# A change to a kernel

A Trainium2 kernel in Tile. Each change is traced through the code before it is run; then its result is given, and at the end why.

## The inputs

From the reference program:

~~~python
kernel_name = 'mk_metaformer_d2_conv_nchw256_4e482f'
~~~

The reference program's inputs, by name, type and shape:

~~~text
x: float32 [4, 256, 64, 64]
L0_conv_w_off: float32 [27, 256, 3, 3]
L0_conv_b_off: float32 [27]
L0_conv_w_conv: float32 [256, 256, 3, 3]
L0_ffn_U_i: float32 [256, 256]
L0_ffn_V_i: float32 [256, 256]
L0_ffn_b_i: float32 [256]
L0_ffn_U_f: float32 [256, 256]
L0_ffn_V_f: float32 [256, 256]
L0_ffn_b_f: float32 [256]
L0_ffn_U_c: float32 [256, 256]
L0_ffn_V_c: float32 [256, 256]
L0_ffn_b_c: float32 [256]
L0_ffn_U_o: float32 [256, 256]
L0_ffn_V_o: float32 [256, 256]
L0_ffn_b_o: float32 [256]
L1_conv_w: float32 [256, 3]
L1_conv_gamma: float32 [256]
L1_conv_beta: float32 [256]
L1_conv_running_mean: float32 [256]
L1_conv_running_var: float32 [256]
L1_ffn_U_i: float32 [256, 256]
L1_ffn_V_i: float32 [256, 256]
L1_ffn_b_i: float32 [256]
L1_ffn_U_f: float32 [256, 256]
L1_ffn_V_f: float32 [256, 256]
L1_ffn_b_f: float32 [256]
L1_ffn_U_c: float32 [256, 256]
L1_ffn_V_c: float32 [256, 256]
L1_ffn_b_c: float32 [256]
L1_ffn_U_o: float32 [256, 256]
L1_ffn_V_o: float32 [256, 256]
L1_ffn_b_o: float32 [256]
~~~

## The kernel

This version passes the check below. Parts that the changes do not touch are left out, as marked.

~~~python
from contextlib import ExitStack
import numpy as np
import concourse.bass as bass
import concourse.tile as tile
from concourse import bass_isa, mybir
from concourse._compat import with_exitstack
from concourse.bass import ds
from concourse.masks import make_identity
F32 = mybir.dt.float32
I32 = mybir.dt.int32
BF16 = mybir.dt.bfloat16
AF = mybir.ActivationFunctionType
# ... lines 13 to 16 left out
P = 128
B, C, H, W = 4, 256, 64, 64
T = H * W
NC = C // P
K = 9
NOM = 27
R = H // 2
NTILE = 2 * W
BLOCK = 3 * NOM
OC = 8
NB = 8
RING = 40
TX, TY = W + 1, H + 2
NENT = TX * TY
WARM = 16
FIRST = 4
# ... lines 33 to 43 left out
def norm_of(nc, pool, st, eps, width=None):
# ... lines 45 to 60 left out
def prepare(tc, pools, const, wts_, x_in, table, errands):
    after = pools["after"]
    nc = Ordered(tc.nc, after)
    ident, from_above, from_below = const
    woff, bias, grid = wts_
    vp, ps_tr, ps_ac, ps_ms, ps_a, ps_b, sm, cm_p, yp = (
        pools[n] for n in ("v", "tr", "acc", "misc", "ga", "gb", "small", "cm", "y")
# ... lines 68 to 91 left out
    def taps(zp, b0, nb, c, xt, first, last):
        lo, hi = max(c - 1, b0), min(c + 2, b0 + nb)
        for e in range(2):
            for k in range(NC):
                nc.tensor.matmul(
# ... lines 97 to 101 left out
                    skip_group_check=True,
                )
    def offsets(p, z):
        o, half = divmod(p, OC)
        if half == 0:
            om[o] = ps_tr.tile([P, 2, OC, NOM], F32, name="om", tag="tr")
        for e in range(2):
            for ky in range(3):
                nc.tensor.matmul(
# ... lines 111 to 115 left out
                    skip_group_check=True,
# ... lines 117 to 160 left out
    N = len(groups)
    blocks = [(max(c - 1, 0), min(c + n + 1, W)) for c, n in groups]
# ... lines 163 to 179 left out
    sts, norms = {}, {}
# ... lines 181 to 185 left out
            st = sm.tile([P, 20, 6], F32, name="st", tag="sth")
            sts[gs[-1]] = st, []
        st, of = sts[gs[-1]]
# ... lines 189 to 200 left out
    def to_table(g):
        c, n = groups[g]
        lo, hi = int(g == 0), n + more[g]
        for e, engine in enumerate((nc.sync if g < N - 3 else nc.gpsimd, nc.gpsimd)):
# ... lines 205 to 208 left out
            elif at[g] == 1:
                last = groups[g - 1][1] + more[g - 1]
# ... lines 211 to 213 left out
            for i in range(B):
                rows = tabs[i, :, 1 + e : 1 + H : 2].rearrange("x y c -> y x c")
                own = columns(e, g, lo - 1, hi)[i * R : (i + 1) * R]
                both = bass.AP(own.tensor, own.offset, [own.ap[0], [C, hi - lo], [1, 2 * C]])
                engine.dma_start(rows[:, c + lo : c + hi], both)
    kept = {}
    def summed(g, zp):
# ... lines 221 to 224 left out
        known = [(blocks[g - 1], kept.pop(g - 1))] if g else []
        if g == N - 1:
            known.append(((split - 2, split), early))
        for (lo, hi), x in known:
# ... lines 229 to 278 left out
    banks = {}
    for g, (c, n) in enumerate(groups):
        ps = (ps_ac, ps_ac) if g % 2 == 0 else (ps_a, ps_b)
        tags = ("acc", "acc") if g % 2 == 0 else ("ga", "gb")
        banks[g] = [p.tile([P, 6 * BLOCK], F32, name=f"z{t}", tag=t) for p, t in zip(ps, tags)]
        b0, b1 = blocks[g]
        for j in range(n):
# ... lines 286 to 290 left out
            taps(banks[g], b0, b1 - b0, c + j, now, j == 0, j == n - 1)
            if j == 0:
                if g:
                    summed(g - 1, banks.pop(g - 1))
                stats(g + 3)
            if j == 1 and g > 1:
                offsets(blocks[g - 1][0], kept[g - 1])
        if g + 1 < N:
            to_table(g + 1)
        while there < N and old[there] <= g - 2:
# ... lines 301 to 304 left out
        if g > 2 and errands:
            errands.pop(0)(nc.sync)
        for o in [*om] if g > 1 and blocks[g - 1][0] % OC else []:
            samples(o, om.pop(o))
    summed(N - 1, banks.pop(N - 1))
    offsets(blocks[N - 1][0], kept[N - 1])
    for o in [*om]:
        samples(o, om.pop(o))
    assert not errands
    return plan
class InOrder:
    def __init__(self, tc):
        self.tc, self.last = tc, {}
    def __call__(self, ins):
        i = ins.ins
        if i.engine in self.last:
            self.tc.add_manual_dep(
                i,
                self.last[i.engine],
# ... lines 324 to 326 left out
        self.last[i.engine] = i.name
# ... lines 328 to 344 left out
def lstm_weights(nc, pool, U, V, bias, tag="", errands=None, space=None):
    do = (lambda fetch: fetch(nc.sync)) if errands is None else errands.append
    if space is None:
        Us = pool.tile([P, NC, 3, C], F32, name=f"Us{tag}")
        Vs = pool.tile([P, NC, 3, C], F32, name=f"Vs{tag}")
    else:
        Us, Vs = (
            space[:, i * NC * 3 * C : (i + 1) * NC * 3 * C].rearrange("p (k g c) -> p k g c", k=NC, g=3)
            for i in range(2)
        )
    bs = pool.tile([P, 3, NC], F32, name=f"bs{tag}")
    for g in range(3):
        for w, a in ((Us, U), (Vs, V)):
            do(lambda queue, g=g, w=w, a=a: queue.dma_start(w[:, :, g, :], a[g].rearrange("(k p) m -> p k m", p=P)))
        def fetch(queue, g=g):
            with nc.allow_non_contiguous_dma(reason="256 numbers"):
                queue.dma_start(bs[:, g, :], bias[g].rearrange("(m p) -> p m", p=P))
        do(fetch)
    return Us, Vs, bs
GATES = (2, 0, 1)
SHARED = ((2, 0), (1,))
def project(nc, G, Us, x, shared=SHARED):
    for gs in shared:
        for g in gs:
            for m in range(NC):
                for k in range(NC):
                    nc.tensor.matmul(
                        G[g][:, m],
# ... lines 373 to 376 left out
                        skip_group_check=True,
                    )
def project_two(nc, G, Us, x, half):
    todo = [(g, m, k) for g in GATES for m in range(NC) for k in range(NC)]
    for g, m, k in todo[half * len(todo) // 2 : (half + 1) * len(todo) // 2]:
        out = G[g][:, m]
        if len(x.shape) > 4:
            out = out.rearrange("p n (b i) -> p n b i", i=x.shape[4])
        nc.tensor.matmul(
# ... lines 386 to 390 left out
            skip_group_check=True,
        )
def recur(nc, G, Vs, h, shared=SHARED):
    for gs in shared:
        for g in gs:
            for m in range(NC):
                for k in range(NC):
                    nc.tensor.matmul(
                        G[g][:, m],
                        Vs[:, k, g, m * P : (m + 1) * P],
# ... lines 401 to 403 left out
                        skip_group_check=True,
                    )
def update(nc, pool, shape, G, bs, h, cell, out):
    tg = pool.tile(shape, F32, name="tg", tag="tg")
    ti = pool.tile(shape, F32, name="ti", tag="ti")
    to = pool.tile(shape, F32, name="to", tag="to")
    hc = pool.tile(shape, F32, name="hc", tag="hc")
    th = pool.tile(shape, F32, name="th", tag="th")
    nc.vector.tensor_mul(hc, h, cell)
    for t, g, f in ((tg, 2, AF.Tanh), (ti, 0, AF.Sigmoid)):
        for m in range(NC):
            nc.scalar.activation(t[:, m], G[g][:, m], f, bias=bs[:, g, m : m + 1])
    nc.vector.tensor_mul(tg, tg, ti)
    nc.vector.tensor_add(cell, hc, tg)
    for m in range(NC):
# ... lines 419 to 424 stand in the diff
def shift(nc, to, guess):
    to, guess = segments(to), segments(guess)
    nc.vector.memset(to[:, :, :, 0:1], 0.0)
    nc.vector.tensor_copy(to[:, :, :, 1:R], guess[:, :, :, 0 : R - 1])
class Spare:
    def __init__(self):
        self.todo = {}
    def give(self, engine, slot, us, do, room=lambda: True, urgent=False, soon=False):
        left = self.todo.setdefault(engine, [])
        at = 0 if urgent else sum(t[4] for t in left) if soon else len(left)
        left.insert(at, (slot, us, do, room, urgent or soon))
    def run(self, engine, slot, us, late=6, more=0.0):
        left = self.todo.get(engine, [])
# ... lines 438 to 449 left out
def sample_and_recur(
    tc, pools, const, wconv, x_in, table, plan, x1, x2, weights, cnt, gate, fetches, errands
):
    nc = Ordered(tc.nc, pools["after"])
    ident = const[0]
    Us, Vs, bs = weights
    vp, ps_tr, ps_ac, ps_ms, ps_a, ps_b, sm, st, cm_p, yp = (
        pools[n] for n in ("v", "tr", "acc", "misc", "ga", "gb", "small", "state", "cm", "y")
    )
    ring, squares = pools["ring"], pools["squares"]
    SQUARES = squares.shape[1] // 4
    shape = [P, NC, P]
    spare = Spare()
    give = spare.give
    PAIRS = NTILE * K // 2
    START = 26 - 9 * FIRST // 2
    SAMPLED = range(FIRST, FIRST + NTILE)
    STEPS = len(ORDER)
# ... lines 468 to 472 left out
    def gather(n):
        r = rounds[n] = {"units": [], "sq": [], "w": [], "v": []}
        for i in range(2):
# ... lines 476 to 480 left out
            sq = squares[:, 4 * k : 4 * k + 4].rearrange("p n c -> p (n c)")
# ... lines 482 to 490 left out
    def scale(n):
        r = rounds[n]
        for i in range(2):
            v = vp.tile([P, C], F32, name="v", tag="v", bufs=6)
            nc.scalar.activation(v, r["sq"][i][:, 0:C], AF.Copy, scale=r["w"][i][0])
            r["v"].append(v)
    def combine(n):
        r = rounds[n]
        for q in range(1, 4):
            for v, sq, w in zip(r["v"], r["sq"], r["w"]):
                nc.vector.scalar_tensor_tensor(v, sq[:, q * C : (q + 1) * C], w[q], v, ALU.mult, ALU.add)
    def turn(n):
        r = rounds[n]
        r["tr"] = ps_tr.tile([P, 2, NC, P], F32, name="tr", tag="tr")
        for i in range(2):
            for k in range(NC):
                nc.tensor.transpose(r["tr"][:, i, k], r["v"][i][:, k * P : (k + 1) * P], ident)
    def copy(n):
        r = rounds[n]
        r["vt"] = vp.tile([P, 2, NC, P], F32, name="vt", tag="vt", bufs=3)
        nc.scalar.copy(r["vt"], r["tr"])
    acc = {}
    def convolve(n, slot):
        r = rounds.pop(n)
        for i, (q, kk) in enumerate(r["units"]):
# ... lines 516 to 518 left out
            for k in range(NC):
                nc.tensor.matmul(
                    acc[p][:, j],
                    r["vt"][:, i, k],
                    wconv[:, k, kk, :],
                    start=((j, kk, k) == (0, 0, 0)),
                    stop=(kk == K - 1 and k == NC - 1),
                    skip_group_check=True,
# ... lines 527 to 529 left out
    through = set(range(FIRST))
# ... lines 531 to 534 left out
    sts = {}
    def stat(b):
        if b not in sts:
            sts[b] = [
                sm.tile([P, 2 * NB], F32, name=n, tag=f"{n}b", bufs=4) for n in ("su", "nm", "ss")
            ]
        return sts[b]
    def plus(x, a, b, j):
        su = stat(b)[0]
        nc.vector.scalar_tensor_tensor(x, x, 1.0, a, ALU.mult, ALU.add, accum_out=su[:, j : j + 1])
    def spread(n, k, b, j, slot):
        su, nm, ss = stat(b)
        nc.scalar.activation(nm[:, j : j + k], su[:, j : j + k], AF.Copy, scale=-1.0 / C)
        for i in range(k):
            c = slice(j + i, j + i + 1)
            sq = sm.tile([P, C], F32, name="sq", tag="sqb", bufs=1)
            nc.scalar.activation(sq, place(n + i)[:, 0], AF.Square, bias=nm[:, c], accum_out=ss[:, c])
        left[b].update(range(j, j + k))
        if b < NTILE // NB - 3:
            parts = (0, 2, 4, 6, 2 * NB if b >= 4 else NB)
        elif b < NTILE // NB:
            parts = (0, 2, 4, 6, NB, 2 * NB)
        elif b == NTILE // NB:
            parts = (0, 2, FIRST, NB, NB + NB // 2, 2 * NB)
        elif b == NTILE // NB + 1:
            parts = (NB, NB + NB // 2, 2 * NB)
        else:
            parts = range(NB, 2 * NB + 1, {STEPS // NB + 1: 2, STEPS // NB: 4}.get(b, NB))
        for lo, hi in zip(parts, parts[1:]):
# ... lines 564 to 578 left out
    def norms(b, lo, hi, slot):
# ... lines 580 to 615 left out
        def last(slot):
# ... lines 617 to 671 left out
        cms[n] = cm_p.tile([P, 2, NC, P], F32, name="cm", tag="cm")
# ... lines 673 to 722 left out
        (y, _), (both, _) = result(n, slot), result(0, slot)
# ... lines 724 to 734 left out
    state = {}
    def begin():
        state["cell"] = st.tile(shape, F32, name="cell", tag="cell")
        state["cguess"] = st.tile(shape, F32, name="cguess", tag="cguess")
        state["hguess"] = st.tile(shape, F32, name="hguess", tag="hguess")
        state["h"] = st.tile(shape, F32, name="h", tag="h", bufs=3)
        state["hc"] = st.tile(shape, F32, name="hc", tag="hc")
# ... lines 742 to 744 left out
    G = {}
    def project_part(n, gs):
        cm = cms[n - n % 2][:, n % 2]
# ... lines 748 to 752 left out
        else:
            at, tag = (ps_tr, "tr") if other else (ps_b, "gb")
            G[n][gs[0]] = at.tile([P, NC, P], F32, name="gb", tag=tag)
# ... lines 756 to 759 left out
    def gates_of(n, gs):
        for g, f in gs:
            name = {2: "tg", 0: "ti", 1: "to"}[g]
            state[name] = st.tile(shape, F32, name=name, tag=name)
            for m in range(NC):
                nc.scalar.activation(state[name][:, m], G[n][g][:, m], f, bias=bs[:, g, m : m + 1])
    def added(n, slot):
        h = state.pop(("h", n))
        taken["ms"] += 1
        ht = ps_ms.tile([P, C], F32, name="ht", tag="ms")
        for k in range(NC):
            nc.tensor.transpose(ht[:, k * P : (k + 1) * P], h[:, k], ident)
        def add(slot):
            b, j = divmod(n, NB)
            plus(place(n)[:, 0], ht, b + 2, NB + j)
            taken["ms"] -= 1
            if n % 2:
                nc.sync.dma_start(x2[:, ORDER[n] - 1 : ORDER[n] + 1], place(n - 1, 2))
            if n >= LAST:
                spread(n, 1, b + 2, NB + j, slot)
            else:
                give("ACT", slot + 1, 0.9, lambda s: spread(n, 1, b + 2, NB + j, s))
        give("DVE", slot + 1, 0.48, add, urgent=n >= LAST)
    def core(s, engine):
        us = 0.0
        for n in sorted({max(0, (2 * (s - START - d)) // 9 + e) for d in range(5) for e in (0, 1)}):
# ... lines 786 to 803 left out
            if engine == "ACT":
# ... lines 805 to 807 left out
                if at == 2:
                    gates_of(n, ((1, AF.Sigmoid),))
                    state["th"] = st.tile(shape, F32, name="th", tag="th")
                    nc.scalar.activation(state["th"], state["c"], AF.Tanh)
                    us += 0.9
            if engine == "DVE":
                if at == 1:
                    nc.vector.tensor_mul(state["tg"], state["tg"], state["ti"])
                    nc.vector.tensor_add(state["c"], state["hc"], state["tg"])
                    us += 0.86
                if at == 2:
                    h = state["hguess"] if n == WARM - 1 else st.tile(shape, F32, name="h", tag="h", bufs=3)
                    nc.vector.tensor_mul(h, state["to"], state["th"])
                    if n >= WARM:
                        state["h", n] = h
                    if n == WARM - 1:
                        h = st.tile(shape, F32, name="h", tag="h", bufs=3)
                        shift(nc, h, state["hguess"])
                        shift(nc, state["cell"], state["cguess"])
                        state["c"] = state["cell"]
                    state["h"] = h
                    if n + 1 < STEPS:
                        state["hc"] = st.tile(shape, F32, name="hc", tag="hc")
                        nc.vector.tensor_mul(state["hc"], h, state["c"])
# ... lines 832 to 837 left out
    def fill(engine, s, us):
        if s < PAIRS + 4:
            spare.run(engine, s, BESIDE[engine] - us)
        elif s > step_slot(STEPS - 1) + 3:
            spare.run(engine, s, 9.0)
        else:
            n = max(n for n in range(STEPS) if step_slot(n) <= s)
            most = ALONE if s < step_slot(LAST) else END if s < step_slot(STEPS - 1) else LASTLY
            spare.run(engine, s, most[engine][s - step_slot(n)], 1000, 9.0 if s < PAIRS + 16 else 0.0)
# ... lines 847 to 849 left out
    for p in range(2):
        fetch(FIRST // 2 + p, nc.scalar)
    s = 0
    while s <= step_slot(STEPS) or not spare.empty():
        if s % 9 == 0 and s // 9 + 2 + FIRST // 2 <= STEPS // 2 - 1:
            p = s // 9 + 2 + FIRST // 2
            fetch(p)
            if 2 * p not in SAMPLED:
                b, q = divmod(2 * p, NB)
                give(
# ... lines 860 to 862 left out
                    lambda slot, b=b, q=q // 2: normed(b, q, *normal[b - NTILE // NB], slot),
                    room("xn", 2),
                )
        if s > PAIRS + 16 and errands:
            errands.pop(0)(nc.sync)
        if 0 <= s - 2 < PAIRS:
            copy(s - 2)
# ... lines 870 to 877 left out
        if fetches:
            fetches.pop(0)(nc.scalar)
# ... lines 880 to 891 left out
    held = ((state["cell"], state["cguess"]), (state["h"], state["hguess"]))
    apart = [differences(nc.gpsimd, st, i, pair) for i, pair in enumerate(held)]
    return early, lambda: count_held(nc, st, cnt, apart)
def differences(engine, st, i, pair):
    d = st.tile([P, NC, P], F32, name="dif", tag=("hc", "tg")[i])
# ... lines 897 to 899 left out
def count_held(nc, st, cnt, apart):
    for i, d in enumerate(apart):
        ok = st.tile([P, NC, P], F32, name="ok", tag="th")
        nc.vector.tensor_scalar(
# ... lines 904 to 907 left out
            ALU.is_le,
            ALU.add,
            accum_out=cnt[:, i : i + 1],
        )
def gated_lstm(tc, pools, const, weights, src, dst, cnt, gate):
    nc = Ordered(tc.nc, pools["after"])
    ident = const[0]
    Us, Vs, bs = weights
    rs_y, low_y, (pg, gb), early = gate
    st, cm_p, sm, ps_ms, yp, vp = (pools[n] for n in ("state", "cm", "small", "misc", "y", "v"))
    shape = [P, NC, P]
    ring = pools["ring"][:, 0 : 4 * NB].rearrange("p (b j) c -> p b j c", b=4)
    assert len(ORDER) % RING == 3 * NB and WARM == 2 * NB
    hx = pools["ring"][:, 4 * NB : 5 * NB]
    SQ = 32
    through_dram = {n: pools["dram"].tile([4, P, 2, C], F32, name=f"{n}d") for n in "xh"}
    N, NBATCH = len(ORDER), len(ORDER) // NB
    def load(b):
        if b < NBATCH:
            t0 = ORDER[b * NB]
            nc.sync.dma_start(ring[:, (b + 1) % 4], src[:, t0 : t0 + NB])
    def store(b, lo=0, hi=NB):
        t0 = ORDER[b * NB]
        nc.sync.dma_start(dst[:, t0 + lo : t0 + hi], ring[:, (b + 1) % 4, lo:hi])
    sts, normal, turned, cms, styles = {}, {}, {}, {}, {}
    def gated(b, j):
        if b >= NBATCH:
# ... lines 935 to 941 stand in the diff
        elif (b, j) in styles:
            d = styles.pop((b, j))
        else:
            d = yp.tile([P, C], F32, name="d", tag="y")
# ... lines 946 to 960 stand in the diff
                lo, _ = part(b, j)
                normalize(nc, xn[:, i], ring[:, (b + 1) % 4, j], *normal[b, lo], j - lo)
            turned[b, p] = xn
    def squares(out, x):
        nc.vector.transpose(
            out.rearrange("p (a k i) -> p a k i", k=NC, i=SQ), x.rearrange("p k (a i) -> p a k i", i=SQ)
        )
    def across(queue, name, slot, out, x):
        d = through_dram[name][slot % 4]
        queue.dma_start(d, x)
        to = d.rearrange("(b j) n (a q) -> a j n b q", b=P // SQ, a=P // SQ)
# ... lines 972 to 977 stand in the diff
            for i in range(2):
                squares(sq[:, i], xn[:, i].rearrange("p (k q) -> p k q", k=NC))
            cm = cm_p.tile([P, 2, C], F32, name="cm", tag="cm")
            across(nc.sync, "x", b * NB // 2 + p, cm, sq)
            cms[b, p] = cm.rearrange("p n (b k i) -> p n k b i", k=NC, i=SQ)
        elif b < NBATCH:
            xn = turned.pop((b, p))
            pt = ps_ms.tile([P, 2, NC, P], F32, name="xt", tag="ys")
            for i in range(2):
                for k in range(NC):
                    nc.tensor.transpose(pt[:, i, k], xn[:, i, k * P : (k + 1) * P], ident)
            turned[b, p] = pt
    def keep(b, p):
# ... lines 991 to 997 stand in the diff
        b, p = n // NB, n % NB // 2
        if half == 0:
            one = ("ga", "gb")[n // 2 % 2]
            banks[n] = {
# ... lines 1002 to 1007 stand in the diff
    def gates_at(n):
        return {g: bank[:, :, n % 2] for g, bank in banks[n - n % 2].items()}
    cell = st.tile(shape, F32, name="cell", tag="cell")
    cguess = st.tile(shape, F32, name="cguess", tag="cguess")
    hguess = st.tile(shape, F32, name="hguess", tag="hguess")
    hc = st.tile(shape, F32, name="hc", tag="hc")
    nc.gpsimd.memset(cguess, 0.0)
    nc.gpsimd.memset(hc, 0.0)
    for b in range(2, 4):
# ... lines 1017 to 1021 left out
    c, last = cguess, None
    for j in range(FIRST, FIRST + 4):
        gated(0, j)
    norms(0, FIRST)
    ready(0, FIRST // 2)
    norm(0, FIRST // 2 + 1)
    project_half(FIRST, 0)
    turn(0, FIRST // 2 + 1)
    project_half(FIRST, 1)
    keep(0, FIRST // 2 + 1)
    for j in range(NB // 2):
# ... lines 1033 to 1050 stand in the diff
        nc.vector.tensor_add(x, x, hx[:, j].rearrange("p (b k i) -> p k b i", k=NC, i=SQ))
        if j % 4 == 3:
            store(b, j - 3, j + 1)
        if j == NB - 1:
            load(b + 4)
    def tiles(b, lo, n):
        for j in range(lo, lo + n):
            gated(b, j)
    def style(b, lo, n):
        for j in range(lo, lo + n):
            d = styles[b, j] = early[ORDER[FIRST + (b * NB + j - FIRST) % (2 * NB - FIRST)]]
# ... lines 1062 to 1081 left out
    def spare(b, j):
        for which, *of in AT_FIRST.get(b * NB + j, ()):
            which(*of)
        if b < 2:
            return
        late = int(b == 2)
        if j == 0 and not late:
            norms(b + 1)
        if 1 + late <= j <= 4 + late:
            norm(b + 1, j - 1 - late)
        if 2 + late <= j <= 5 + late:
            turn(b + 1, j - 2 - late)
            keep(b + 1, j - 2 - late)
# ... lines 1095 to 1103 stand in the diff
        out = hguess if n == WARM - 1 else st.tile(shape, F32, name="h", tag="h", bufs=3)
        for t, g, f in ((tg, 2, AF.Tanh), (ti, 0, AF.Sigmoid), (to, 1, AF.Sigmoid)):
            for m in range(NC):
# ... lines 1107 to 1113 stand in the diff
            h = st.tile(shape, F32, name="h", tag="h", bufs=3)
            shift(nc, h, hguess)
            shift(nc, cell, cguess)
            c = cell
        if n + 1 < N:
# ... lines 1119 to 1124 stand in the diff
                store(last[0], 0, NB // 2)
        if len(adds) > 3 or adds and b == NBATCH - 1:
            add(*adds.pop(0))
        if j == NB - 1 and b < 2:
# ... lines 1129 to 1134 stand in the diff
    count_held(nc, st, cnt, [differences(nc.vector, st, i, x) for i, x in enumerate(((cell, cguess), (h, hguess)))])
class Gate:
    def __init__(self, tc, pools, const, params):
        self.tc, self.pools, self.const, self.params = tc, pools, const, params
        kp = pools["keep"]
        self.low = kp.tile([P, NTILE], F32, name="glow", tag="glow")
        self.rs = kp.tile([P, NTILE], F32, name="grs", tag="grs")
        self.mx = kp.tile([P, 2, C], F32, name="gmx", tag="gmx")
        self.lanes = kp.tile([P, 2, 2, C], F32, name="lanes", tag="lanes")
        self.pq = None
        self.own = kp.tile([P, B], F32, name="own", tag="own")
    def scaled(self, nc, gamma, rvar):
        nc.vector.tensor_scalar(rvar, rvar, 1e-5, None, ALU.add)
        ws, scale, rmean, beta = self.params
        nc.vector.tensor_mul(scale, gamma, inv_sqrt(nc, self.pools["small"], rvar, NC))
        for k in range(NC):
            nc.vector.tensor_scalar(ws[:, k], ws[:, k], scale[:, k : k + 1], None, ALU.mult)
        nc.vector.tensor_mul(rmean, rmean, scale)
        nc.vector.tensor_sub(beta, beta, rmean)
    def begin(self):
# ... lines 1155 to 1157 left out
        ident = self.const[0]
        nc.vector.tensor_reduce(self.own, ident.rearrange("p (i r) -> p i r", i=B), AX.X, ALU.add)
    def add(self, nc, x, tiles, sums):
        new = self.pq is None
        if new:
            self.pq = self.pools["misc"].tile([P, 2, NC, B], F32, name="pq", tag="ys")
        for q in sums:
            for k in range(NC):
                for i in tiles:
                    nc.tensor.matmul(
                        self.pq[:, q, k],
                        x[:, q, i, k * P : (k + 1) * P],
                        self.own,
                        start=(new and q + k + i == 0),
                        stop=(len(tiles) == 1 and q + k == 2),
                        skip_group_check=True,
                    )
    def gates(self, early, meanwhile):
        nc = Ordered(self.tc.nc, self.pools["after"])
        ident = self.const[0]
        sm, ps_ms, wk = (self.pools[n] for n in ("small", "misc", "median"))
        space = self.pools["squares"].rearrange("p n c -> p (n c)")
        ws, scale, rmean, beta = self.params
        NU = NC * 3
# ... lines 1182 to 1184 left out
        steps = wk.tile([P, B - 1, NU], BF16, name="steps", tag="steps")
        nc.gpsimd.memset(ones, 1.0)
        nc.gpsimd.memset(less, -1.0)
        for j in range(NU):
            nc.gpsimd.memset(steps[:, :, j : j + 1], float(j))
# ... lines 1190 to 1196 left out
        for k in range(NC):
            nc.tensor.transpose(pm[:, k], mx[:, k * P : (k + 1) * P], ident)
# ... lines 1199 to 1203 left out
        nc.vector.tensor_scalar(me, pq[:, 0].rearrange("p k i -> p i k"), 1.0 / T, None, ALU.mult)
        va = wk.tile([P, B * NC], F32, name="va", tag="va")
        va3 = va.rearrange("p (i k) -> p i k", i=B)
        nc.vector.scalar_tensor_tensor(va3, me, float(T), me, ALU.mult, ALU.mult)
        nc.vector.tensor_sub(va3, pq[:, 1].rearrange("p k i -> p i k"), va3)
        nc.vector.tensor_scalar(va, va, 1.0 / (T - 1.0), 1e-30, ALU.mult, ALU.max)
        r = inv_sqrt(nc, sm, va, B * NC)
        nc.vector.tensor_mul(u[:, :, :, 2], va3, r.rearrange("p (i k) -> p i k", i=B))
        uf = u.rearrange("p i k s -> p i (k s)")
        columns = u.rearrange("p i k s -> p (i k s)")
        ub = space[:, 0 : B * P * NU].rearrange("p (g n) -> p g n", n=4 * P)
        banks = [(at, self.pools[at]) for at in ("acc", "acc", "tr", "tr", "ga", "gb")]
        own = []
        for g, (tag, ps) in enumerate(banks):
            bank = ps.tile([P, 4 * P], F32, name=f"u{tag}", tag=tag)
            for n in range(4):
                c = 4 * g + n
                nc.tensor.transpose(
                    bank[:, n * P : (n + 1) * P], columns[:, c : c + 1].to_broadcast([P, P]), ident
                )
            if g == 1:
                nc.vector.tensor_copy(ub[:, g], bank)
# ... lines 1226 to 1232 stand in the diff
        net = wk.tile([P, NU], F32, name="net", tag="net")
        both = wk.tile([P, NU], F32, name="both", tag="both")
        cols = self.pools["ga"].tile([P, 4 * P], F32, name="cols", tag="ga")[:, 0 : IN_ROWS * NU]
        nc.tensor.matmul(cols, ones, steps, start=True, stop=False, skip_group_check=True)
        for i in range(IN_ROWS):
            each_ub = space[:, i * P * NU : (i + 1) * P * NU]
            for j in range(NU):
                cmp = self.pools["cm"].tile([P, 2, NC, P], F32, name="cmp", tag="cm")
                cmp = cmp.rearrange("p a k q -> p (a k q)").bitcast(BF16)[:, 0 : (NU - j) * P]
                nc.vector.tensor_scalar(
                    cmp, each_ub[:, j * P :], uf[:, i, j : j + 1], None, ALU.is_le, ALU.add, accum_out=le[:, i, j : j + 1]
                )
                for k in range(j + 1, NU):
                    at = i * NU + k
                    nc.tensor.matmul(
                        cols[:, at : at + 1],
                        cmp[:, (k - j) * P : (k - j + 1) * P],
                        less,
                        start=False,
# ... lines 1252 to 1262 stand in the diff
        nc.tensor.matmul(idle[:, 0, 0:2], ident, le[:, 0, 0:2], start=True, stop=True)
        def turn_over(n):
            for _ in range(n):
# ... lines 1266 to 1272 stand in the diff
            nc.vector.tensor_scalar(here[:, n], le, float(place), BIG, ALU.is_le, ALU.mult)
        nc.vector.scalar_tensor_tensor(
            here, here, -1.0, uf.unsqueeze(1).to_broadcast([P, 2, B, NU]), ALU.mult, ALU.subtract
        )
        nc.vector.tensor_reduce(pick, here, AX.X, ALU.max)
        mid = wk.tile([P, 2, B], F32, name="mid", tag="mid")
        nc.gpsimd.partition_all_reduce(
            mid.rearrange("p n i -> p (n i)"), pick.rearrange("p n i -> p (n i)"), P, bass_isa.ReduceOp.max
        )
        med = wk.tile([P, B], F32, name="med", tag="med")
        nc.vector.tensor_add(med, mid[:, 0], mid[:, 1])
        e = wk.tile([P, B, NU], F32, name="e", tag="e")
        e3 = wk.tile([P, B, NU], F32, name="e3", tag="e3")
        nc.vector.scalar_tensor_tensor(
            e, med.unsqueeze(2).to_broadcast([P, B, NU]), 0.5, uf, ALU.mult, ALU.add
# ... lines 1288 to 1290 left out
        nc.vector.tensor_mul(e3, e3, each(ws.rearrange("p k s -> p (k s)"), NU))
        z = wk.tile([P, B, NC], F32, name="z", tag="z")
        nc.vector.tensor_reduce(z, e3.rearrange("p i (k s) -> p i k s", k=NC), AX.X, ALU.add)
# ... lines 1294 to 1296 left out
        for k in range(NC):
            nc.scalar.activation(
                G2[:, k].rearrange("p (i r) -> p i r", i=B), z[:, :, k : k + 1].to_broadcast([P, B, R]), AF.Sigmoid
            )
            nc.tensor.transpose(pg[:, k * P : (k + 1) * P], G2[:, k], ident)
        turn_over(10)
        gb = self.pools["keep"].tile([P, C], F32, name="gb", tag="gb")
        nc.scalar.copy(gb, pg)
        return self.rs, self.low, (pg, gb), early
def rstd(nc, out, var, eps):
    nc.scalar.activation(out, var, AF.Sqrt, bias=eps)
# ... lines 1308 to 1311 left out
def over_chunks(ap):
    a = ap.unsqueeze(1)
    return a.to_broadcast([a.shape[0], NC, *a.shape[2:]])
def project_all(nc, G, Us, x):
    for g in GATES:
        for m in range(NC):
            for k in range(NC):
                nc.tensor.matmul(
                    G[g][:, m],
# ... lines 1321 to 1324 left out
                    skip_group_check=True,
                )
def recur_all(nc, G, Vs, h):
    for g in GATES:
        for m in range(NC):
            for k in range(NC):
                nc.tensor.matmul(
                    G[g][:, m],
                    Vs[:, k, g, m * P : (m + 1) * P],
# ... lines 1334 to 1336 left out
                    skip_group_check=True,
                )
def lstm_in_order(tc, X, const, U, V, bias):
    nc = tc.nc
    _, mean_w, _, eps5 = const
    shape = [P, NC, B]
    with ExitStack() as ctx:
        wp = ctx.enter_context(tc.tile_pool(name="ow", bufs=1))
        wk = ctx.enter_context(tc.tile_pool(name="ok", bufs=2))
        st = ctx.enter_context(tc.tile_pool(name="os", bufs=3))
        ps_g = ctx.enter_context(tc.tile_pool(name="op_g", bufs=1, space=PSUM))
        ps_s = ctx.enter_context(tc.tile_pool(name="op_s", bufs=2, space=PSUM))
        Us, Vs, bs = lstm_weights(nc, wp, U, V, bias)
        hist = wp.tile([P, NC, B, W + 1], F32, name="hist")
        cell = wp.tile(shape, F32, name="ocell")
        nc.vector.memset(hist[:, :, :, W : W + 1], 0.0)
        nc.vector.memset(cell, 0.0)
        X5 = X.rearrange("p k b (x y) -> p k b x y", y=H)
        with tc.For_i(0, H, 1) as i:
# ... lines 1356 to 1368 left out
            G = [ps_g.tile([P, NC, B, W], F32, name=f"oG{g}") for g in range(3)]
            project_all(nc, G, Us, d)
            nc.vector.tensor_copy(hist[:, :, :, 0:1], hist[:, :, :, W : W + 1])
            for t in range(W):
                recur_all(nc, [g[:, :, :, t] for g in G], Vs, hist[:, :, :, t])
                update(nc, st, shape, [g[:, :, :, t] for g in G], bs, hist[:, :, :, t], cell, hist[:, :, :, t + 1])
# ... lines 1375 to 1377 left out
def channel_gate(tc, X, const, w, gamma, beta, mean, var):
    nc = tc.nc
    _, mean_w, eps6, eps5 = const
    NB = 512
    NU = NC * 3
    BIG = 3.0e38
    with ExitStack() as ctx:
        wp = ctx.enter_context(tc.tile_pool(name="gw", bufs=1))
        dram = ctx.enter_context(tc.tile_pool(name="gd", bufs=2, space=DRAM))
        yp = ctx.enter_context(tc.tile_pool(name="gy", bufs=1))
        wk = ctx.enter_context(tc.tile_pool(name="gk", bufs=2))
        ps = ctx.enter_context(tc.tile_pool(name="gp", bufs=4, space=PSUM))
# ... lines 1390 to 1399 left out
        for b in range(B):
# ... lines 1401 to 1425 left out
            uf = u.rearrange("p k s -> p (k s)")
            nc.sync.dma_start(ud, uf)
            ub = wk.tile([P, P * NU], F32, name="ub", tag="ub")
            nc.sync.dma_start(ub, ud.rearrange("(a p) s -> a (p s)", a=1).to_broadcast([P, P * NU]))
            lt = wk.tile([P, NU], F32, name="lt", tag="lt")
            le = wk.tile([P, NU], F32, name="le", tag="le")
            cmp = wk.tile([P, P * NU], F32, name="cmp", tag="cmp")
            for j in range(NU):
                nc.vector.tensor_scalar(cmp, ub, uf[:, j : j + 1], None, ALU.is_lt, ALU.add, accum_out=lt[:, j : j + 1])
                nc.vector.tensor_scalar(cmp, ub, uf[:, j : j + 1], None, ALU.is_le, ALU.add, accum_out=le[:, j : j + 1])
            pick = wk.tile([P, 2], F32, name="pick", tag="pick")
            for i, place in enumerate((P * NU // 2 - 1, P * NU // 2)):
                here = wk.tile([P, NU], F32, name="here", tag="here")
                cand = wk.tile([P, NU], F32, name="cand", tag="cand")
                nc.vector.tensor_scalar(here, lt, float(place), None, ALU.is_le)
                nc.vector.scalar_tensor_tensor(here, le, float(place), here, ALU.is_gt, ALU.mult)
                nc.vector.tensor_mul(cand, uf, here)
                nc.vector.tensor_scalar(here, here, 1.0, BIG, ALU.subtract, ALU.mult)
# ... lines 1444 to 1448 left out
            nc.vector.tensor_scalar(med, mid[:, 0:1], mid[:, 1:2], 0.5, ALU.add, ALU.mult)
# ... lines 1450 to 1456 left out
            nc.vector.tensor_reduce(z, e3, AX.X, ALU.add)
# ... lines 1458 to 1461 left out
            nc.scalar.activation(gate, z, AF.Sigmoid)
            for k in range(NC):
                x = X[:, k, b, 0:T]
                nc.vector.scalar_tensor_tensor(x, y[:, k, :], gate[:, k : k + 1], x, ALU.mult, ALU.add)
def in_order(tc, x1, out, ffn, gate):
    nc = tc.nc
    with ExitStack() as ctx:
        cp = ctx.enter_context(tc.tile_pool(name="oc", bufs=1))
        X = cp.tile([P, NC, B, T], F32, name="X")
        ident = cp.tile([P, P], F32, name="oident")
        make_identity(nc, ident)
# ... lines 1473 to 1478 left out
        const = (ident, mean_w, eps6, eps5)
        def each_tile():
            for t in range(NTILE):
                e, x = divmod(t, W)
                yield t, [X[:, :, im, x * H + e : (x + 1) * H : 2] for im in range(B)]
        with ExitStack() as ctx2:
            tp = ctx2.enter_context(tc.tile_pool(name="oin", bufs=2))
            ps = ctx2.enter_context(tc.tile_pool(name="oin_p", bufs=2, space=PSUM))
            for t, cols in each_tile():
# ... lines 1488 to 1490 left out
                for k in range(NC):
                    nc.tensor.transpose(pt[:, k], a[:, k * P : (k + 1) * P], ident)
# ... lines 1493 to 1497 left out
        with ExitStack() as ctx2:
            tp = ctx2.enter_context(tc.tile_pool(name="oout", bufs=2))
            ps = ctx2.enter_context(tc.tile_pool(name="oout_p", bufs=2, space=PSUM))
            for t, cols in each_tile():
# ... lines 1502 to 1505 left out
                for k in range(NC):
                    nc.tensor.transpose(pt[:, k * P : (k + 1) * P], c[:, k], ident)
# ... lines 1508 to 1511 left out
def metaformer_kernel(ctx: ExitStack, tc: tile.TileContext, a: dict, out: bass.AP):
    nc = tc.nc
    fp = ctx.enter_context(tc.tile_pool(name="flag", bufs=1))
    dr = ctx.enter_context(tc.tile_pool(name="dram", bufs=1, space=DRAM))
    cnt = fp.tile([P, 2, 2], F32, name="cnt")
    x1 = dr.tile([P, NTILE, C], F32, name="x1d")
    x2 = dr.tile([P, NTILE, C], F32, name="x2d")
    ffn = [[[a[f"L{layer}_ffn_{kind}_{g}"] for g in "ioc"] for kind in "UVb"] for layer in range(2)]
    gate = [a[f"L1_conv_{n}"] for n in ("w", "gamma", "beta", "running_mean", "running_var")]
    with ExitStack() as main:
        def pool(name, bufs, space=None):
            kw = {} if space is None else {"space": space}
            return main.enter_context(tc.tile_pool(name=name, bufs=bufs, **kw))
        cp = pool("const", 1)
        pools = {
            "v": pool("v", 4),
            "small": pool("small", 2),
            "state": pool("state", 1),
            "cm": pool("cm", 6),
# ... lines 1531 to 1540 left out
        ident = cp.tile([P, P], F32, name="ident")
        pools["identity"] = a["ident"]
        from_above, from_below = (cp.tile([P, P], F32, name=n) for n in ("from_above", "from_below"))
        const = (ident, from_above, from_below)
        pools["ring"] = cp.tile([P, RING, C], F32, name="ring")
        pools["squares"] = cp.tile([P, RING, C], F32, name="squares")
        pools["numbers"] = lambda table: table.rearrange("e (c a) -> (e c) a", a=1)
        pools["after"] = InOrder(tc)
        woff = cp.tile([P, NC, K * NOM], F32, name="woff")
        pools["w_off"] = a["w_off"].rearrange("(n p) k o -> p n (k o)", p=P)
        bias = cp.tile([P, NOM], F32, name="bias")
        pools["b_off"] = a["b_off"].rearrange("(a o) -> a o", a=1).to_broadcast([P, NOM])
# ... lines 1553 to 1558 stand in the diff
            lstm_weights(nc, cp, *ffn[n], tag=n, errands=errands[n], space=pools["plan"] if n else None)
            for n in range(2)
        ]
        ws = cp.tile([P, NC, 3], F32, name="ws")
        gamma, beta, rmean, rvar = vec = [
            cp.tile([P, NC], F32, name=name) for name in ("gamma", "beta", "rmean", "rvar")
        ]
        scale = cp.tile([P, NC], F32, name="scale")
        gt = Gate(tc, pools, const, (ws, scale, rmean, beta))
        gt.raw = gamma, rvar
# ... lines 1569 to 1573 left out
        plan = prepare(
# ... lines 1575 to 1577 left out
            (woff, bias, (a["grid"], a["first"])),
            a["x"],
            table,
            [lambda queue: queue.dma_start(wconv, w_conv), lambda queue: gt.begin(), gate_weights],
        )
        early, held = sample_and_recur(
            tc, pools, const, wconv, a["x"], table, plan, x1, x2, weights[0], cnt[:, 0], gt, *errands
        )
        gated_lstm(tc, pools, const, weights[1], x2, out, cnt[:, 1], gt.gates(early, held))
    held = fp.tile([P, 1], F32, name="held")
    nc.vector.tensor_reduce(held, cnt.rearrange("p l i -> p (l i)"), AX.X, ALU.add)
# ... lines 1589 to 1605 left out
def tiles_of(x):
    return np.ascontiguousarray(x.reshape(B, W, R, 2, C).transpose(0, 2, 3, 1, 4)).reshape(P, NTILE, C)
def from_tiles(r):
    return r.reshape(B, R, 2, W, C).transpose(0, 3, 1, 2, 4).reshape(B, W, H, C)
def kernel(**inputs):
# ... lines 1611 to 1618 left out
    w = host.pop("L0_conv_w_off").reshape(NOM, C, K)[om][:, :, taps.reshape(3, 3)[::-1].reshape(K)]
    host["w_off"] = np.ascontiguousarray(w.transpose(1, 2, 0))
    host["b_off"] = np.ascontiguousarray(host.pop("L0_conv_b_off")[om])
    w = host.pop("L0_conv_w_conv").reshape(C, C, K)[:, :, taps]
    host["w_conv"] = np.ascontiguousarray(w.transpose(1, 2, 0))
    host["grid"], host["first"] = sampling_grid()
    host["ident"] = np.eye(P, dtype=np.float32)
    nc = bacc.Bacc("TRN2", target_bir_lowering=False, num_devices=1)
    aps = {
        n: nc.dram_tensor(f"in_{n}_dram", v.shape, mybir.dt.from_np(v.dtype), kind="ExternalInput").ap()
        for n, v in host.items()
    }
    out = nc.dram_tensor("out_0_dram", (P, NTILE, C), F32, kind="ExternalOutput").ap()
# ... lines 1632 to 1635 left out
~~~

## The check

Each version is built for the chip and then run in the instruction-level simulator with its race detector on. The run must end, and the outputs must be finite and agree with the reference within bounds. A version can fail by a data race, a semaphore race, a deadlock, NaN or inf, wrong values, a read of memory that it has not written, or a refusal by the build. The simulator fills memory that was never written with NaN and refuses most reads of bytes that still belong to an earlier tile. Tile gives a tile its slot at its first write; tiles of one tag take their slots in the order in which the code first writes them, while other ready work may be reordered; a deadlock over slots is found when the kernel is built. The race detector takes semaphore waits and drains, with what follows from them, as order. Queue order serves between TensorE's matmuls and transposes, except in the row-tile case below; on another engine it does not order a compute instruction's write after an earlier compute instruction's read, whatever the distance. It also counts as data races, when nothing orders them, two engines on one PSUM bank and 32-partition quadrant, reads included; two matmuls from different row tiles of one tiling mode into one bank and quadrant; and two Pool instructions in which different Q7 cores both read or both write the same 16 partitions, the cores being counted from each operand's start partition. A wait on an engine's compute instruction covers its earlier compute instructions. Most reads of SBUF or PSUM bytes last written under another tensor's name are refused, padding included.

## Change 1, to the kernel above

~~~diff
--- before.py
+++ after.py
@@ -419,6 +419,20 @@
         nc.scalar.activation(to[:, m], G[1][:, m], AF.Sigmoid, bias=bs[:, 1, m : m + 1])
     nc.scalar.activation(th, cell, AF.Tanh)
     nc.vector.tensor_mul(out, to, th)
+def recur_by_half(nc, G, Vs, h):
+    cell = [(m, g) for m in range(NC) for g in GATES[:2]]
+    out = [(m, GATES[2]) for m in range(NC)]
+    for gates in (cell, out):
+        for k in range(NC):
+            for m, g in gates:
+                nc.tensor.matmul(
+                    G[g][m],
+                    Vs[:, k, g, m * P : (m + 1) * P],
+                    h[k],
+                    start=False,
+                    stop=(k == NC - 1),
+                    skip_group_check=True,
+                )
 def segments(x):
     return x.rearrange("p k (i r) -> p k i r", i=B)
 ORDER = [*range(NTILE - WARM, NTILE), *range(NTILE)]
@@ -935,7 +949,7 @@
             return
         t, x = ORDER[b * NB] + j, ring[:, (b + 1) % 4, j]
         lo, hi = part(b, j)
-        if j == lo:
+        if j == lo and not known(b, j // 2):
             sts[b, lo] = sm.tile([P, 20, 6], F32, name="st", tag="sth")[:, : hi - lo]
         if b < 2:
             d = early[t]
@@ -946,15 +960,17 @@
             normalize(nc, d, x, rs_y, low_y, t)
         nc.vector.tensor_mul(d, d, pg if b == 0 and j == FIRST else gb)
         nc.vector.tensor_add(x, x, d)
+        if known(b, j // 2):
+            return
         nc.vector.bn_stats(sts[b, lo][:, j - lo], x)
     def part(b, j):
-        parts = {0: (FIRST, NB), 1: (0, NB // 2, NB)}.get(b, (0, NB))
+        parts = {0: (FIRST, NB), 1: (0, NB // 2, NB), NBATCH - 2: (0, FIRST, NB)}.get(b, (0, NB))
         return next((lo, hi) for lo, hi in zip(parts, parts[1:]) if j < hi)
     def norms(b, lo=0):
-        if b < NBATCH:
+        if b < NBATCH and (b, lo) in sts:
             normal[b, lo] = norm_of(nc, sm, sts.pop((b, lo)), 1e-5, 20)
     def norm(b, p):
-        if b < NBATCH:
+        if b < NBATCH and not known(b, p):
             xn = yp.tile([P, 2, C], F32, name="xn", tag="xn")
             for i in range(2):
                 j = 2 * p + i
@@ -972,6 +988,8 @@
         for a in range(P // SQ):
             queue.dma_start(out[a * SQ : (a + 1) * SQ].rearrange("p n (b q) -> p n b q", b=P // SQ), to[a])
     def turn(b, p):
+        if known(b, p):
+            return
         if 2 < b < NBATCH:
             xn = turned.pop((b, p))
             sq = vp.tile([P, 2, C], F32, name="sqx", tag="vt", bufs=3)
@@ -991,7 +1009,21 @@
         if b < min(3, NBATCH):
             cms[b, p] = cm_p.tile([P, 2, NC, P], F32, name="cm", tag="cm")
             nc.scalar.copy(cms[b, p], turned.pop((b, p)))
-    banks = {}
+    banks, saved = {}, {}
+    SAME = NTILE
+    homes = [
+        t[:, i * 12 * P : (i + 1) * 12 * P].rearrange("p (b w n q) -> p b w n q", b=3, w=2, n=2)
+        for t in (pools["wconv"].rearrange("p k o c -> p (k o c)"), pools["squares"].rearrange("p n c -> p (n c)"))
+        for i in range(3)
+    ]
+    def save(n, gates):
+        if n < WARM:
+            if n not in saved:
+                saved[n] = homes[(n - FIRST) // 2]
+            for g in gates:
+                nc.scalar.copy(saved[n][:, 2] if g == 1 else saved[n][:, 0:NC, GATES.index(g)], banks[n][g])
+    def known(b, p):
+        return b * NB + 2 * p >= FIRST + SAME
     def project_half(n, half):
         if n >= N:
             return
@@ -1002,6 +1034,17 @@
                 g: pools[at].tile([P, NC, 2, P], F32, name=f"g{at}", tag=at)
                 for g, at in zip(GATES, ("acc", "tr", one))
             }
+        if known(b, p):
+            for i in ((0, 1), (2,))[half]:
+                nc.tensor.matmul(
+                    banks[n][GATES[i]].rearrange("p w n q -> p (w n q)"),
+                    ident,
+                    saved[n - SAME][:, i].rearrange("p w n q -> p (w n q)"),
+                    start=True,
+                    stop=False,
+                    skip_group_check=True,
+                )
+            return
         project_two(nc, banks[n], Us, cms[b, p], half)
         if half == 1:
             del cms[b, p]
@@ -1033,18 +1076,25 @@
         gated(1, j)
     norms(1, 0)
     blocks, adds = {}, []
+    def turned_by_squares(to, out):
+        if not isinstance(out, list):
+            squares(to, out)
+            return
+        to = to.rearrange("p (a k i) -> p a k i", k=NC, i=SQ)
+        for k in range(NC):
+            nc.vector.transpose(to[:, :, k], out[k].rearrange("p (a i) -> p a i", i=SQ))
     def put(b, j, out):
         if b < NBATCH - 1:
             if j % 2 == 0:
                 blocks[b, j] = vp.tile([P, 2, C], F32, name="sqh", tag="vt", bufs=3)
-            squares(blocks[b, j - j % 2][:, j % 2], out)
+            turned_by_squares(blocks[b, j - j % 2][:, j % 2], out)
             if j % 2:
                 across(nc.gpsimd, "h", (b * NB + j) // 2, hx[:, j - 1 : j + 1], blocks.pop((b, j - 1)))
                 adds.extend([(b, j - 1), (b, j)])
             return
         ht = ps_ms.tile([P, C], F32, name="ht", tag="ms")
         for k in range(NC):
-            nc.tensor.transpose(ht[:, k * P : (k + 1) * P], out[:, k], ident)
+            nc.tensor.transpose(ht[:, k * P : (k + 1) * P], out[k] if isinstance(out, list) else out[:, k], ident)
         nc.vector.tensor_add(ring[:, (b + 1) % 4, j], ring[:, (b + 1) % 4, j], ht)
     def add(b, j):
         x = ring[:, (b + 1) % 4, j].rearrange("p (k b i) -> p k b i", k=NC, i=SQ)
@@ -1095,9 +1145,55 @@
         of = ((), (0,), (1,), (2,), (3,), (4,), (5, 6), (7,)), ((), (), (0,), (1,), (2,), (3,), (4, 5), (6, 7))
         for t in of[late][j]:
             gated(b + 2, t)
+    state = {}
+    def halves(tag):
+        t = st.tile(shape, F32, name=tag, tag=tag)
+        return [t[:, k] for k in range(NC)]
+    def by_half(n, b, j):
+        nonlocal last
+        if not state:
+            state["h"] = [h[:, k] for k in range(NC)]
+            state["hc"] = [hc[:, k] for k in range(NC)]
+            state["c"] = [c[:, k] for k in range(NC)]
+        apart = [banks[n - n % 2][g][:, :, n % 2] for g in GATES]
+        G = {2: [x[:, 0] for x in apart[:NC]], 0: [x[:, 1] for x in apart[:NC]], 1: [apart[2][:, m] for m in range(NC)]}
+        recur_by_half(nc, G, Vs, state["h"])
+        tg, ti, to, th = (halves(t) for t in ("tg", "ti", "to", "th"))
+        cs, hcs = state["c"], state["hc"]
+        state["out"] = st.tile(shape, F32, name="h", tag="h", bufs=3)
+        out = [state["out"][:, k] for k in range(NC)]
+        def act(t, g, f, m):
+            nc.scalar.activation(t[m], G[g][m], f, bias=bs[:, g, m : m + 1])
+        def cell_of(m):
+            nc.vector.tensor_mul(tg[m], tg[m], ti[m])
+            nc.vector.tensor_add(cs[m], hcs[m], tg[m])
+        for m in range(NC):
+            act(tg, 2, AF.Tanh, m)
+            act(ti, 0, AF.Sigmoid, m)
+        for m in range(NC):
+            cell_of(m)
+        for m in range(NC):
+            act(to, 1, AF.Sigmoid, m)
+            nc.scalar.activation(th[m], cs[m], AF.Tanh)
+        for m in range(NC):
+            nc.vector.tensor_mul(out[m], to[m], th[m])
+            if n + 1 < N:
+                nc.vector.tensor_mul(hcs[m], out[m], cs[m])
+        state["h"] = out
+        project_half(n - n % 2 + 2, n % 2)
+        put(*last)
+        if last[:2] == (NBATCH - 1, NB // 2 - 1):
+            store(last[0], 0, NB // 2)
+        if len(adds) > 3 or adds and b == NBATCH - 1:
+            add(*adds.pop(0))
+        last = (b, j, out)
+        spare(b, j)
     for n in range(FIRST, N):
         b, j = divmod(n, NB)
         G = gates_at(n)
+        if n >= FIRST + SAME:
+            by_half(n, b, j)
+            continue
         if n > FIRST:
             recur(nc, G, Vs, h, [(g,) for g in GATES])
         tg, ti, to, th = (st.tile(shape, F32, name=t, tag=t) for t in ("tg", "ti", "to", "th"))
@@ -1107,7 +1203,11 @@
                 nc.scalar.activation(t[:, m], G[g][:, m], f, bias=bs[:, g, m : m + 1])
         nc.vector.tensor_mul(tg, tg, ti)
         nc.vector.tensor_add(c, hc, tg)
+        if n == FIRST:
+            save(n, (2, 0))
         nc.scalar.activation(th, c, AF.Tanh)
+        if n == FIRST:
+            save(n, (1,))
         nc.vector.tensor_mul(out, to, th)
         h = out
         if n == WARM - 1:
@@ -1119,6 +1219,8 @@
             hc = st.tile(shape, F32, name="hc", tag="hc")
             nc.vector.tensor_mul(hc, h, c)
         project_half(n - n % 2 + 2, n % 2)
+        if n % 2:
+            save(n + 1, (0,))
         if last is not None:
             put(*last)
             if last[:2] == (NBATCH - 1, NB // 2 - 1):
@@ -1129,6 +1231,8 @@
             load(b + 4)
         last = (b, j, out) if n >= WARM else None
         spare(b, j)
+        save(n - n % 2 + 2, ((2,), (1,))[n % 2])
+    h = state["out"]
     put(*last)
     assert not adds
     store(last[0], NB // 2, NB)
@@ -1226,7 +1330,7 @@
             else:
                 nc.scalar.copy(ub[:, g], bank)
         meanwhile()
-        IN_ROWS = B - 1
+        IN_ROWS, OWN = B - 1, 2
         minus = wk.tile([P, NU], F32, name="minus", tag="minus")
         nc.scalar.activation(minus, uf[:, IN_ROWS], AF.Copy, scale=-1.0)
         le = wk.tile([P, B, NU], F32, name="le", tag="le")
@@ -1252,11 +1356,17 @@
                         stop=(i == IN_ROWS - 1 and j == NU - 2),
                         skip_group_check=True,
                     )
-        for j in range(NU):
+        last_ub = space[:, IN_ROWS * P * NU : B * P * NU]
+        for j in range(OWN):
+            cmp = self.pools["cm"].tile([P, 2, NC, P], F32, name="cmp", tag="cm")
+            cmp = cmp.rearrange("p a k q -> p (a k q)").bitcast(BF16)[:, 0 : NU * P]
+            nc.vector.tensor_scalar(
+                cmp, last_ub, uf[:, IN_ROWS, j : j + 1], None, ALU.is_le, ALU.add, accum_out=le[:, IN_ROWS, j : j + 1]
+            )
+        for j in range(OWN, NU):
             sg = self.pools["y"].tile([P, P * NU], F32, name="sg", tag="y")
             c = slice(j, j + 1)
-            each_ub = space[:, IN_ROWS * P * NU : B * P * NU]
-            nc.scalar.activation(sg, each_ub, AF.Sign, bias=minus[:, c], accum_out=net[:, c])
+            nc.scalar.activation(sg, last_ub, AF.Sign, bias=minus[:, c], accum_out=net[:, c])
             nc.scalar.activation(sg, sg, AF.Square, accum_out=both[:, c])
         nc.vector.tensor_add(le[:, 0:IN_ROWS], le[:, 0:IN_ROWS], cols.rearrange("p (i n) -> p i n", n=NU))
         idle = self.pools["acc"].tile([P, 2, C], F32, name="idle", tag="acc")
@@ -1266,7 +1376,7 @@
                 nc.tensor.matmul(idle, ident, self.pools["squares"][:, RING - 2 :], start=True, stop=True)
         turn_over(4)
         nc.vector.tensor_add(net, net, both)
-        nc.vector.tensor_scalar(le[:, IN_ROWS], net, -0.5, float(P * NU), ALU.mult, ALU.add)
+        nc.vector.tensor_scalar(le[:, IN_ROWS, OWN:], net[:, OWN:], -0.5, float(P * NU), ALU.mult, ALU.add)
         pick = wk.tile([P, 2, B], F32, name="pick", tag="pick")
         here = wk.tile([P, 2, B, NU], F32, name="here", tag="here")
         for n, place in enumerate((P * NU // 2 - 1, P * NU // 2)):
@@ -1553,6 +1663,7 @@
         wconv = cp.tile([P, NC, K, C], F32, name="wconv")
         table = dr.tile([B * NENT, 2 * C], F32, name="table")
         w_conv = a["w_conv"].rearrange("(n p) k o -> p n k o", p=P)
+        pools["wconv"] = wconv
         pools["plan"] = cp.tile([P, NTILE * 5 * K], F32, name="plan")
         errands = [[], []]
         weights = [
~~~

### Trace

1. Hunks in order.
 - `recur_by_half`: new PE matmuls into `G[g][m]`, reading `Vs` and `h[k]`.
 - `gated`, `part`, `norms`, `norm`, `turn`: skip statistics, normalization and turning for `known` tiles. They touch tag `sth`, `sts`, `normal`, `turned`, `cms`.
 - `homes`, `saved`, `save`, `known`: ACT copies from banks `acc`, `tr`, `ga`/`gb` into `wconv` and `squares`.
 - `project_half`: identity matmuls put saved sums back into the banks.
 - `turned_by_squares`, `put`: accept a list of two halves.
 - `by_half`: steps n >= 132, tags `tg`, `ti`, `to`, `th`, `h`, plus `hc` and `cell` in place.
 - Loop: calls of `save`, and `h = state["out"]`.
 - `gates`: `OWN = 2` columns of the last row move from ACT to DVE. They touch `cmp` (tag `cm`), `le`, `net`, `both`.
 - `pools["wconv"] = wconv`.

2. Which steps are known? NTILE = 128 and ORDER has 144 entries, so N = 144 and NBATCH = 18. `b * NB + 2 * p >= 132` gives b = 16 with p >= 2, and all of b = 17. ORDER[132] = 116 and ORDER[4] = 112 + 4 = 116; ORDER[143] = 127 = ORDER[15]. The tiles coincide, so `saved[n - SAME]` names the right projection.

3. Statistics. For b = 16, parts are (0, 4, 8). At j = 0, `known(16, 0)` is false and the `st` slice of 4 is made. At j = 4 it is true, none is made, and `gated` returns before `bn_stats`. `norms(16)` finds (16, 0) with four columns written; `norms(17)` finds no key. `norm(16, 0)` and `norm(16, 1)` look up `normal[16, 0]`. `turn` pops only what `norm` set. Closed by `if known(b, p): return`.

4. Do the homes fit? One home is 12 * 128 = 1536 floats. `wconv` has 2 * 9 * 256 = 4608 = 3 * 1536; `squares` has 10240, of which 4608 are used. n = 4, 6, ..., 14 gives homes 0 to 5. `ub` in `squares` covers floats 0 to 3071, but its readers in `gates` are traced before `gated_lstm`, so Tile sees the write after read on the same tile. Whether `early` lies in these bytes is decided in left-out lines.

5. Are the saves taken before the recurrence adds to the banks? For n = 4 there is no `recur`, and `save(4, (2, 0))` and `save(4, (1,))` precede step 5. Of twelve projections, half 0 covers gate 2 (four) and gate 0 with m = 0 (two). At n = 4 the end saves gate 2 of 6. At n = 5, after half 1, gate 0 is saved and then gate 1, all before `recur` of n = 6. The last is `save(14, (1,))` at n = 13; 16 fails `n < WARM`. Tile orders PE writes against ACT reads.

6. Layout. Gates 2 and 0 go to `saved[n][:, m, w]` with w = 0 or 1; gate 1 goes to block 2. On return block 0 fills bank `acc` with m = 0, block 1 fills `tr` with m = 1, each 2 * 2 * 128 = 512 fp32 columns, one bank. In `by_half`, `x[:, 0]` of both banks is gate 2 and `x[:, 1]` gate 0, matching. `start=True` covers the whole bank, so every bit is set and the following `start=False` matmuls accumulate, as the Trainium skill's PSUM page states for `first_mm`. Operands are SBUF, output PSUM.

7. `by_half` on slots. At n = 132 `state` takes halves of the current `h`, `hc`, `c`. Each step makes one `tg`, `ti`, `to`, `th` and an `h` with bufs=3. The first write of `h` at step n needs the readers of the tile three back, which are `recur`, `put` and the multiply into `hc` in earlier steps. `hcs[m]` is rewritten in place after `cell_of` read it, both on DVE under Tile's tracking. At n = 143 `hc` is not rewritten, and `dif` on tag `hc` comes later. `h = state["out"]` is a whole tile for `differences`. No cycle appears.

8. `put` with a list: `to[:, :, k]` is [P, 4, 32] and `out[k]` is split as (a, i) into the same shape, the same 32 by 32 blocks as `squares`. At n = 132 `last` is still a tile and takes the old path. At b = 17 `out[k]` is a [P, 128] SBUF operand of the PE transpose. Closed.

9. The DVE columns in `gates`. `cmp` is 512 floats seen as 1024 bf16, of which 768 are used. `last_ub` is [P, 768], written through `ub`. `le[:, 3, 0]` and `le[:, 3, 1]` are full counts of elements at most u, the same quantity as the ACT form -0.5 * (net + both) + 768. Later `le[:, IN_ROWS, OWN:]` fills columns 2 to 5 and does not clobber 0 and 1. `le` is therefore fully written before `idle` and `here` read it.

10. Now `net` and `both`. `net = wk.tile([P, NU], ...)` and `both = wk.tile([P, NU], ...)` are fresh tiles of six columns. Their only writers are `nc.scalar.activation(sg, last_ub, AF.Sign, ..., accum_out=net[:, c])` and `nc.scalar.activation(sg, sg, AF.Square, accum_out=both[:, c])`, inside `for j in range(OWN, NU)`. First trip j = 2 writes column 2; the last, j = 5, writes column 5. Columns 0 and 1 have no writer.

11. Is there a reader of columns 0 and 1? The diff's context keeps `nc.vector.tensor_add(net, net, both)`, over all six columns. It stands before the narrowed `net[:, OWN:]` line, and was not narrowed with it. Could a memset lie in between? The lines from the allocation of `net` to the two activations are all printed, through the hunk at 1252; they hold the `cols` matmuls, the `cmp` loops and the two new loops. From there to the add stand the `le` add, `idle` and `turn_over`. None writes `net` or `both`. The previous version wrote all six columns with `range(NU)`, so the read was legal there.

12. Does the discarded result excuse it? Columns 0 and 1 of the sum feed nothing, since the next line takes `net[:, OWN:]`, so the final output would not carry the NaN. The check, however, counts a read of memory that was not written. Whether these bytes are NaN-filled or still belong to an older tile, DVE fetches 8 bytes per partition from each of two tiles with no writer. This holds on every schedule.

13. Weighing. The saved projections (riskiest: ACT writes into `wconv` and `squares`) and the half steps close on the printed lines, apart from where `early` lives. The certain fault is the full-width `tensor_add` over `net` and `both` with columns 0 and 1 unwritten; it lies in `gates`, traced before `gated_lstm`, so it is met before the saved projections matter. The forecast is a refused read of unwritten memory.

Verdict before the run: it reads memory that it has not written, or goes out of bounds (chance of passing: 4 in 100).

### Result

The version read memory that it had not written, or went out of bounds.

~~~text
RuntimeError: Attempt to read data for sbuf tensor net_27494 (id: 3400) accessed memory that's partially uninitialized
~~~

## Trying a fix

Steps 10 to 12 found this fault. The `net` of the message is the tile of `NU` = 6 columns that step 10 names, partially uninitialized because columns 0 and 1 lost their writer. The repair narrows the add to the columns `OWN:`, the only ones read afterwards.

~~~diff
--- before.py
+++ after.py
@@ -1376,5 +1376,5 @@
                 nc.tensor.matmul(idle, ident, self.pools["squares"][:, RING - 2 :], start=True, stop=True)
         turn_over(4)
-        nc.vector.tensor_add(net, net, both)
+        nc.vector.tensor_add(net[:, OWN:], net[:, OWN:], both[:, OWN:])
         nc.vector.tensor_scalar(le[:, IN_ROWS, OWN:], net[:, OWN:], -0.5, float(P * NU), ALU.mult, ALU.add)
         pick = wk.tile([P, 2, B], F32, name="pick", tag="pick")
~~~

The add now reads columns 2 to 5 of `net` and `both`, each written by its activation, and the next line reads the same four. Columns 0 and 1 of `le[:, IN_ROWS]` come from the new vector loop. No space or count changes. The remaining risk is a fault hidden behind this one: the saved projections in `squares` could overlap `early`, whose place rests on left-out lines. A pass is likely. Chance of passing: 85 in 100.

The patched version passed the check.

The run confirms that the narrowed add ends the unwritten read and that the version then passes the check; it was not run on a chip. The patch cures the fault, adds no order and gives up no part of the change. The overlap of `squares` with `early`, which the forecast feared from left-out lines, did not show as a failure; no run tested the saved sums alone.

## Why change 1 failed

The check refuses most reads of unwritten bytes, this add's among them, whether or not the result is used later. Before the change, `for j in range(NU):` filled all six columns, which made the whole-tile add legal.

On a chip the old add would put leftover bytes into two columns that the next line, `net[:, OWN:]`, does not read, and it works element by element, so by the code only the checker objects. Not run.

The trace in hindsight. The forecast was right. Steps 10 and 11 decided it, and step 12 rightly held that the discarded sums do not excuse the read.

Step 9 is false in "`le` is therefore fully written before `idle` and `here` read it". Columns 2 to 5 of row `IN_ROWS` are written by the `tensor_scalar` that follows `turn_over(4)`, after the `idle` matmul. That matmul reads only `le[:, 0, 0:2]`, which is written by then; `here` does come after the full write. Step 10 is too wide in "Their only writers": the add itself writes all six columns of `net`; before it, columns 0 and 1 have no writer.

Step 4 left the place of `early` to left-out lines. The patched version, which passed, settles for the check the closing of step 7 on slots; it does not settle that doubt or the saved sums. The trace named no second fault, and the run showed none.

To carry over. When a change leaves some columns of a tile without a writer, check every later read that spans them, even one whose extra columns are discarded afterwards.
